# Second attention layer: new interleaving of the pipelined steps, and different waits ahead of the max-score and score matmuls

A Trainium2 kernel in raw Bass, reviewed for correctness before it was run.

## The reference

~~~python
import numpy as np
import jax
import jax.numpy as jnp
def _softmax(x, axis=-1):
    return jax.nn.softmax(x, axis=axis)
def _gelu(x):
    return jax.nn.gelu(x, approximate=True)
def _silu(x):
    return jax.nn.silu(x)
def _sigmoid(x):
    return jax.nn.sigmoid(x)
def _layernorm(x, axis=-1, eps=1e-05):
    m = jnp.mean(x, axis=axis, keepdims=True)
    v = jnp.var(x, axis=axis, keepdims=True)
    return (x - m) / jnp.sqrt(v + eps)
def _scatter_add(tgt, idx, src, axis=0):
    return tgt.at[idx].add(src)
def _segment_sum(src, seg, n):
    return jax.ops.segment_sum(src, seg, n)
kernel_name = 'mk_flamingo_gated_d2_seqx_r4_bbfdb1'
def setup_inputs(seed: int=0):
    np.random.seed(seed)
    _w = jnp.asarray
    def _rec_inputs():
        import jax
        import jax.numpy as jnp
        _rk = jax.random.key(seed)
        x = -0.0002928 + 1 * jax.random.normal(jax.random.fold_in(_rk, 1), (16, 256, 256), jnp.float32)
        _lenS = 256 - jax.random.randint(jax.random.fold_in(_rk, 7), (16,), 0, max(1, 256 // 4) + 1, jnp.int32)
        _lenS2 = 77 - jax.random.randint(jax.random.fold_in(_rk, 8), (16,), 0, max(1, 77 // 4) + 1, jnp.int32)
        _ctx_1024P = jax.random.normal(jax.random.fold_in(_rk, 11), (16, 16, 256), jnp.float32)
        _ctx_1024c = jax.random.dirichlet(jax.random.fold_in(_rk, 511), 0.3 * jnp.ones((16,), jnp.float32), (16, 77))
        _ctx_1024t = jnp.einsum('bsk,bkd->bsd', _ctx_1024c, _ctx_1024P)
        _ctx_1024t = _ctx_1024t * jax.lax.rsqrt(jnp.mean(jnp.square(_ctx_1024t)) + 1e-12) * 0.953939
        ctx_1024 = -0.000191848 + 0.999787 * (_ctx_1024t + 0.3 * jax.random.normal(jax.random.fold_in(_rk, 611), (16, 77, 256), jnp.float32))
        _g = jax.random.normal(jax.random.fold_in(_rk, 9001), (2, 2), jnp.float32)
        _g = jnp.sign(_g) * jnp.maximum(jnp.abs(_g), 1.0) + (_g == 0) * 1.0
        g_xattn = _g[0]
        g_ffn = _g[1]
        return (x, ctx_1024, g_xattn, g_ffn)
    x, ctx_1024, g_xattn, g_ffn = _rec_inputs()
    def _L0_xattn_setup():
        import jax, jax.numpy as jnp
        import numpy as np
        D_MODEL = 256
        NUM_HEADS = 16
        DEPTH = D_MODEL // NUM_HEADS
        key = jax.random.key(seed)
        ks = jax.random.split(key, 10)
        B, T, C = (2, 512, 768)
        s = 1.0 / np.sqrt(D_MODEL)
        inp = {'x': jax.random.normal(ks[0], (B, T, D_MODEL), dtype=jnp.float32), 'context': jax.random.normal(ks[1], (B, C, D_MODEL), dtype=jnp.float32), 'Wq': jax.random.normal(ks[2], (D_MODEL, D_MODEL), dtype=jnp.float32) * s, 'bq': jnp.zeros((D_MODEL,), dtype=jnp.float32), 'Wk': jax.random.normal(ks[3], (D_MODEL, D_MODEL), dtype=jnp.float32) * s, 'bk': jnp.zeros((D_MODEL,), dtype=jnp.float32), 'Wv': jax.random.normal(ks[4], (D_MODEL, D_MODEL), dtype=jnp.float32) * s, 'bv': jnp.zeros((D_MODEL,), dtype=jnp.float32), 'Wo': jax.random.normal(ks[5], (D_MODEL, D_MODEL), dtype=jnp.float32) * s, 'bo': jnp.zeros((D_MODEL,), dtype=jnp.float32)}
        return inp
    _L0_xattn_all = _L0_xattn_setup()
    _L0_xattn_in = {k: v for k, v in _L0_xattn_all.items() if k in ('Wq', 'bq', 'Wk', 'bk', 'Wv', 'bv', 'Wo', 'bo')}
    del _L0_xattn_all
    def _L0_ffn_setup():
        import jax, jax.numpy as jnp
        import numpy as np
        BLOCK = 32
        W_BITS = 4
        ACT_BITS = 16
        def act_qdq(x):
            qmax = 2.0 ** (ACT_BITS - 1) - 1.0
            scale = jnp.maximum(jnp.max(jnp.abs(x)) / qmax, 1e-12)
            return jnp.clip(jnp.round(x / scale), -qmax - 1.0, qmax) * scale
        def fixed_qdq_u16(x):
            scale = 1.0 / 65536.0
            return jnp.clip(jnp.round(x / scale), 0.0, 65535.0) * scale
        def lpbq_dequant(w):
            O, I = w.shape
            qmax = 2.0 ** (W_BITS - 1) - 1.0
            wb = w.reshape(O, I // BLOCK, BLOCK)
            s = jnp.maximum(jnp.max(jnp.abs(wb), axis=-1, keepdims=True) / qmax, 1e-12)
            wq = jnp.clip(jnp.round(wb / s), -qmax - 1.0, qmax) * s
            return wq.reshape(O, I)
        key = jax.random.key(seed)
        k1, k2, k3, k4 = jax.random.split(key, 4)
        B, S, H, I = (2, 1024, 256, 768)
        x = jax.random.normal(k1, (B, S, H), jnp.float32)
        w_gate = jax.random.normal(k2, (I, H), jnp.float32) * 0.02
        w_up = jax.random.normal(k3, (I, H), jnp.float32) * 0.02
        w_down = jax.random.normal(k4, (H, I), jnp.float32) * 0.02
        return {'x': x, 'w_gate': w_gate, 'w_up': w_up, 'w_down': w_down}
    _L0_ffn_all = _L0_ffn_setup()
    _L0_ffn_in = {k: v for k, v in _L0_ffn_all.items() if k in ('w_gate', 'w_up', 'w_down')}
    del _L0_ffn_all
    def _L1_xattn_setup():
        import jax, jax.numpy as jnp
        import numpy as np
        B, N, M = (2, 512, 512)
        Q_DIM = 256
        HEADS = 8
        DIM_HEAD = 64
        INNER = HEADS * DIM_HEAD
        key = jax.random.key(seed)
        ks = jax.random.split(key, 7)
        s_in = 1.0 / np.sqrt(Q_DIM)
        s_out = 1.0 / np.sqrt(INNER)
        return {'x': jax.random.normal(ks[0], (B, N, Q_DIM), dtype=jnp.float32), 'context': jax.random.normal(ks[1], (B, M, Q_DIM), dtype=jnp.float32), 'Wq': jax.random.normal(ks[2], (Q_DIM, INNER), dtype=jnp.float32) * s_in, 'Wk': jax.random.normal(ks[3], (Q_DIM, INNER), dtype=jnp.float32) * s_in, 'Wv': jax.random.normal(ks[4], (Q_DIM, INNER), dtype=jnp.float32) * s_in, 'Wo': jax.random.normal(ks[5], (INNER, Q_DIM), dtype=jnp.float32) * s_out, 'bo': jax.random.normal(ks[6], (Q_DIM,), dtype=jnp.float32) * 0.01}
    _L1_xattn_all = _L1_xattn_setup()
    _L1_xattn_in = {k: v for k, v in _L1_xattn_all.items() if k in ('Wq', 'Wk', 'Wv', 'Wo', 'bo')}
    del _L1_xattn_all
    def _L1_ffn_setup():
        import jax, jax.numpy as jnp
        import numpy as np
        D_MODEL = 256
        EXPANSION = 4
        D_HIDDEN = D_MODEL * EXPANSION
        NUM_STAGES = int(np.log2(D_HIDDEN))
        def butterfly(y, weights, dim):
            lead = y.shape[:-1]
            for stage in range(weights.shape[0]):
                s = 2 ** stage
                nb = dim // (2 * s)
                yr = y.reshape(*lead, nb, 2, s)
                a = yr[..., 0, :]
                b = yr[..., 1, :]
                w = weights[stage].reshape(nb, s, 2, 2)
                na = w[..., 0, 0] * a + w[..., 0, 1] * b
                nb2 = w[..., 1, 0] * a + w[..., 1, 1] * b
                y = jnp.stack([na, nb2], axis=-2).reshape(*lead, dim)
            return y
        key = jax.random.key(seed)
        ks = jax.random.split(key, 6)
        B, S = (4, 512)
        x = jax.random.normal(ks[0], (B, S, D_MODEL), jnp.float32)
        W_exp = jax.random.normal(ks[1], (D_MODEL, D_HIDDEN), jnp.float32) * 0.02
        b_exp = jnp.zeros((D_HIDDEN,), jnp.float32)
        up_weights = jax.random.normal(ks[2], (NUM_STAGES, D_HIDDEN // 2, 2, 2), jnp.float32) * 0.02
        up_bias = jnp.zeros((D_HIDDEN,), jnp.float32)
        down_weights = jax.random.normal(ks[3], (NUM_STAGES, D_HIDDEN // 2, 2, 2), jnp.float32) * 0.02
        W_con = jax.random.normal(ks[4], (D_HIDDEN, D_MODEL), jnp.float32) * 0.02
        b_con = jnp.zeros((D_MODEL,), jnp.float32)
        down_bias = jnp.zeros((D_MODEL,), jnp.float32)
        return dict(x=x, W_exp=W_exp, b_exp=b_exp, up_weights=up_weights, up_bias=up_bias, down_weights=down_weights, W_con=W_con, b_con=b_con, down_bias=down_bias)
    _L1_ffn_all = _L1_ffn_setup()
    _L1_ffn_in = {k: v for k, v in _L1_ffn_all.items() if k in ('W_exp', 'b_exp', 'up_weights', 'up_bias', 'down_weights', 'W_con', 'b_con', 'down_bias')}
    del _L1_ffn_all
    return {'x': x, 'ctx_1024': ctx_1024, 'g_xattn': g_xattn, 'g_ffn': g_ffn, 'L0_xattn_Wq': _L0_xattn_in['Wq'], 'L0_xattn_bq': _L0_xattn_in['bq'], 'L0_xattn_Wk': _L0_xattn_in['Wk'], 'L0_xattn_bk': _L0_xattn_in['bk'], 'L0_xattn_Wv': _L0_xattn_in['Wv'], 'L0_xattn_bv': _L0_xattn_in['bv'], 'L0_xattn_Wo': _L0_xattn_in['Wo'], 'L0_xattn_bo': _L0_xattn_in['bo'], 'L0_ffn_w_gate': _L0_ffn_in['w_gate'], 'L0_ffn_w_up': _L0_ffn_in['w_up'], 'L0_ffn_w_down': _L0_ffn_in['w_down'], 'L1_xattn_Wq': _L1_xattn_in['Wq'], 'L1_xattn_Wk': _L1_xattn_in['Wk'], 'L1_xattn_Wv': _L1_xattn_in['Wv'], 'L1_xattn_Wo': _L1_xattn_in['Wo'], 'L1_xattn_bo': _L1_xattn_in['bo'], 'L1_ffn_W_exp': _L1_ffn_in['W_exp'], 'L1_ffn_b_exp': _L1_ffn_in['b_exp'], 'L1_ffn_up_weights': _L1_ffn_in['up_weights'], 'L1_ffn_up_bias': _L1_ffn_in['up_bias'], 'L1_ffn_down_weights': _L1_ffn_in['down_weights'], 'L1_ffn_W_con': _L1_ffn_in['W_con'], 'L1_ffn_b_con': _L1_ffn_in['b_con'], 'L1_ffn_down_bias': _L1_ffn_in['down_bias']}
def reference(x, ctx_1024, g_xattn, g_ffn, L0_xattn_Wq, L0_xattn_bq, L0_xattn_Wk, L0_xattn_bk, L0_xattn_Wv, L0_xattn_bv, L0_xattn_Wo, L0_xattn_bo, L0_ffn_w_gate, L0_ffn_w_up, L0_ffn_w_down, L1_xattn_Wq, L1_xattn_Wk, L1_xattn_Wv, L1_xattn_Wo, L1_xattn_bo, L1_ffn_W_exp, L1_ffn_b_exp, L1_ffn_up_weights, L1_ffn_up_bias, L1_ffn_down_weights, L1_ffn_W_con, L1_ffn_b_con, L1_ffn_down_bias):
    import jax
    import jax.numpy as jnp
    def _L0_xattn_ref(x, context, Wq, bq, Wk, bk, Wv, bv, Wo, bo):
        import jax, jax.numpy as jnp
        import numpy as np
        D_MODEL = 256
        NUM_HEADS = 16
        DEPTH = D_MODEL // NUM_HEADS
        B, T, D = x.shape
        C = context.shape[1]
        H, d = (NUM_HEADS, DEPTH)
        q = x @ Wq.T + bq
        k = context @ Wk.T + bk
        v = context @ Wv.T + bv
        q = q.reshape(B, T, H, d).transpose(0, 2, 1, 3)
        k = k.reshape(B, C, H, d).transpose(0, 2, 1, 3)
        v = v.reshape(B, C, H, d).transpose(0, 2, 1, 3)
        scores = jnp.einsum('bhtd,bhcd->bhtc', q, k) / jnp.sqrt(jnp.asarray(d, x.dtype))
        attn = jax.nn.softmax(scores, axis=-1)
        out = jnp.einsum('bhtc,bhcd->bhtd', attn, v)
        out = out.transpose(0, 2, 1, 3).reshape(B, T, D)
        return out @ Wo.T + bo
    def _L0_ffn_ref(x, w_gate, w_up, w_down):
        import jax, jax.numpy as jnp
        import numpy as np
        BLOCK = 32
        W_BITS = 4
        ACT_BITS = 16
        def act_qdq(x):
            qmax = 2.0 ** (ACT_BITS - 1) - 1.0
            scale = jnp.maximum(jnp.max(jnp.abs(x)) / qmax, 1e-12)
            return jnp.clip(jnp.round(x / scale), -qmax - 1.0, qmax) * scale
        def fixed_qdq_u16(x):
            scale = 1.0 / 65536.0
            return jnp.clip(jnp.round(x / scale), 0.0, 65535.0) * scale
        def lpbq_dequant(w):
            O, I = w.shape
            qmax = 2.0 ** (W_BITS - 1) - 1.0
            wb = w.reshape(O, I // BLOCK, BLOCK)
            s = jnp.maximum(jnp.max(jnp.abs(wb), axis=-1, keepdims=True) / qmax, 1e-12)
            wq = jnp.clip(jnp.round(wb / s), -qmax - 1.0, qmax) * s
            return wq.reshape(O, I)
        x = act_qdq(x)
        up = act_qdq(x @ lpbq_dequant(w_up).T)
        gate = act_qdq(x @ lpbq_dequant(w_gate).T)
        sig = fixed_qdq_u16(jax.nn.sigmoid(gate))
        gate = act_qdq(gate * sig)
        o = act_qdq(gate * up)
        return o @ lpbq_dequant(w_down).T
    def _L1_xattn_ref(x, context, Wq, Wk, Wv, Wo, bo):
        import jax, jax.numpy as jnp
        import numpy as np
        B, N, M = (2, 512, 512)
        Q_DIM = 256
        HEADS = 8
        DIM_HEAD = 64
        INNER = HEADS * DIM_HEAD
        scale = DIM_HEAD ** (-0.5)
        def split_heads(t):
            b, n, _ = t.shape
            return t.reshape(b, n, HEADS, DIM_HEAD).transpose(0, 2, 1, 3)
        q = split_heads(x @ Wq)
        k = split_heads(context @ Wk)
        v = split_heads(context @ Wv)
        sim = jnp.einsum('bhid,bhjd->bhij', q, k) * scale
        attn = jax.nn.softmax(sim, axis=-1)
        out = jnp.einsum('bhij,bhjd->bhid', attn, v)
        out = out.transpose(0, 2, 1, 3).reshape(x.shape[0], x.shape[1], INNER)
        return out @ Wo + bo
    def _L1_ffn_ref(x, W_exp, b_exp, up_weights, up_bias, down_weights, W_con, b_con, down_bias):
        import jax, jax.numpy as jnp
        import numpy as np
        D_MODEL = 256
        EXPANSION = 4
        D_HIDDEN = D_MODEL * EXPANSION
        NUM_STAGES = int(np.log2(D_HIDDEN))
        def butterfly(y, weights, dim):
            lead = y.shape[:-1]
            for stage in range(weights.shape[0]):
                s = 2 ** stage
                nb = dim // (2 * s)
                yr = y.reshape(*lead, nb, 2, s)
                a = yr[..., 0, :]
                b = yr[..., 1, :]
                w = weights[stage].reshape(nb, s, 2, 2)
                na = w[..., 0, 0] * a + w[..., 0, 1] * b
                nb2 = w[..., 1, 0] * a + w[..., 1, 1] * b
                y = jnp.stack([na, nb2], axis=-2).reshape(*lead, dim)
            return y
        h = jnp.einsum('bsd,dh->bsh', x, W_exp) + b_exp
        h = butterfly(h, up_weights, D_HIDDEN)
        h = jax.nn.gelu(h + up_bias, approximate=False)
        h = butterfly(h, down_weights, D_HIDDEN)
        y = jnp.einsum('bsh,hd->bsd', h, W_con) + b_con
        return y + down_bias
    x = x + jnp.tanh(g_xattn[0]) * _L0_xattn_ref(_layernorm(x, axis=-1), ctx_1024, L0_xattn_Wq, L0_xattn_bq, L0_xattn_Wk, L0_xattn_bk, L0_xattn_Wv, L0_xattn_bv, L0_xattn_Wo, L0_xattn_bo)
    x = x + jnp.tanh(g_ffn[0]) * _L0_ffn_ref(_layernorm(x, axis=-1), L0_ffn_w_gate, L0_ffn_w_up, L0_ffn_w_down)
    x = x + jnp.tanh(g_xattn[1]) * _L1_xattn_ref(_layernorm(x, axis=-1), ctx_1024, L1_xattn_Wq, L1_xattn_Wk, L1_xattn_Wv, L1_xattn_Wo, L1_xattn_bo)
    x = x + jnp.tanh(g_ffn[1]) * _L1_ffn_ref(_layernorm(x, axis=-1), L1_ffn_W_exp, L1_ffn_b_exp, L1_ffn_up_weights, L1_ffn_up_bias, L1_ffn_down_weights, L1_ffn_W_con, L1_ffn_b_con, L1_ffn_down_bias)
    return x
_drawn_inputs = setup_inputs
def setup_inputs(seed=0):
    import zlib
    import numpy as np
    out = dict(_drawn_inputs(seed))
    spreads = {'g_ffn': (-1.0, 0.6),
     'L0_xattn_bq': (0.0, 0.511),
     'L0_xattn_bk': (0.0, 0.8),
     'L0_xattn_bv': (0.0, 0.1),
     'L0_xattn_bo': (0.0, 0.1),
     'L1_ffn_b_exp': (0.0, 0.1),
     'L1_ffn_up_bias': (0.0, 0.1),
     'L1_ffn_b_con': (0.0, 0.1),
     'L1_ffn_down_bias': (0.0, 0.1)}
    factors = {'L0_ffn_w_gate': 2.923, 'L0_ffn_w_up': 2.786, 'L0_ffn_w_down': 2.779, 'L1_xattn_bo': 7.066}
    for name, (base, spread) in spreads.items():
        noise = np.random.default_rng([zlib.crc32(name.encode()), seed]).standard_normal(out[name].shape)
        drawn = base * np.exp(spread * noise) if base else spread * noise
        out[name] = jnp.asarray(drawn.astype(out[name].dtype))
    for name, factor in factors.items():
        out[name] = (out[name] * factor).astype(out[name].dtype)
    return out
~~~

## The kernel before

This version passed the check below.

Parts that the change does not touch are left out, as marked.

~~~python
from contextlib import ExitStack
import concourse.bass as bass
from concourse import mybir
F32 = mybir.dt.float32
F32R = mybir.dt.float32r
I16 = mybir.dt.int16
U16 = mybir.dt.uint16
ALU = mybir.AluOpType
ACT = mybir.ActivationFunctionType
AX = mybir.AxisListType
RMAX = bass.bass_isa.ReduceOp.max
P = 128
D = 256
DC = D // P
B = 16
T = 256
TT = T // P
S = 77
NT = B * TT
LN_EPS = 1e-5
BLOCK = 32
ACT_MAX = 32767.0
TINY = 1e-12
GT = 512
# ... lines 25 to 33 left out
def attention(nc, env, layer, heads, inner, wqkv, wo, bq, bk, bv, gbias, gate, ctx_t, x_in):
    d = inner // heads
    C = inner // P
    HPC = P // d
    HP = heads // 2
    NP = C // 2
    NG = TT * heads // 4
    DV = d + 1
    SCALE = float(d) ** -0.5
# ... lines 43 to 47 left out
    NMX = len(mx_banks)
# ... lines 49 to 54 left out
    with ctx:
        def sb(name, shape, dt=F32):
            return ctx.enter_context(nc.sbuf_tensor(f"a{layer}_{name}", shape, dt))
        def sem(name):
            sems.append(nc.alloc_semaphore(f"a{layer}_{name}"))
# ... lines 60 to 76 left out
        with setup:
            def tmp(name, shape, dt=F32):
                return setup.enter_context(nc.sbuf_tensor(f"a{layer}_{name}", shape, dt))
# ... lines 80 to 92 left out
            KN = [(0, 412), (412, 410), (822, 410)]
            KJ = [(c, n0, n) for c in range(C) for n0, n in KN]
            N_SMALL = 4 + (3 if first else 0)
# ... lines 96 to 138 left out
                dve.wait_ge(o_rounded, 1)
                dve.tensor_tensor(wo_lo[:], wo_raw[:], wo_hi[:].bitcast(F32), ALU.subtract)
                dve.wait_ge(g_done, 1)
                dve.tensor_scalar(gb[:], bo_raw[:], tg[:, 0:1], None, ALU.mult)
                for n, (c, n0, nn) in enumerate(KJ):
                    dve.wait_ge(k_rounded, n + 1)
                    bias = bqk[:, 1, c:c + 1] if first else 0.0
                    dve.scalar_tensor_tensor(
                        out=k_lo[:, c, n0:n0 + nn], in0=(T0, T1)[n % 2][:, 0:nn], scalar=bias,
                        in1=k_hi[:, c, n0:n0 + nn].bitcast(F32), op0=ALU.add, op1=ALU.subtract,
                    ).then_inc(k_done, 1)
                dve.wait_ge(v_cleared, 2)
                for b in range(B):
                    dve.wait_ge(v_sum, b + 1)
                    src = (S0, S1)[b % 2][0:S, 0:inner].rearrange("p (h v) -> p h v", h=heads)
                    dst = values[0:S, b, :, 0:d]
                    if first:
                        dve.tensor_tensor(dst, src, bv_all[0:S, :].rearrange("p (h v) -> p h v", h=heads),
                                          ALU.add).then_inc(v_done, 1)
                    else:
                        dve.tensor_copy(dst, src).then_inc(v_done, 1)
            @block.tensor
            def _(pe):
                pe.wait_ge(w_split, 1)
                pe.wait_ge(c_split, 1)
                for n, (c, n0, nn) in enumerate(KJ):
                    if n >= 2:
                        pe.wait_ge(k_done, n - 1)
                    for kc in range(DC):
                        cols = slice(inner + c * P, inner + (c + 1) * P)
                        last = three_passes(nc, (T0, T1)[n % 2][:, 0:nn], w_hi[:, kc, cols], w_lo[:, kc, cols],
                                            c_hi[:, kc, n0:n0 + nn], c_lo[:, kc, n0:n0 + nn],
                                            kc == 0, kc == DC - 1)
                    last.then_inc(k_sum, 1)
                for b in range(B):
                    if b >= 2:
                        pe.wait_ge(v_done, b - 1)
                    for kc in range(DC):
                        last = three_passes(nc, (S0, S1)[b % 2][0:S, 0:inner],
                                            c_hi[:, kc, b * S:(b + 1) * S], c_lo[:, kc, b * S:(b + 1) * S],
                                            w_hi[:, kc, 2 * inner:3 * inner], w_lo[:, kc, 2 * inner:3 * inner],
                                            kc == 0, kc == DC - 1)
                    last.then_inc(v_sum, 1)
        mv = sb("mv", [P, TT, 2])
        bn = sb("bn", [P, TT, 6])
        var = sb("var", [P, TT])
        rstd = sb("rstd", [P, TT])
        xn = sb("xn", [P, TT, D])
        xt_hi = sb("xt_hi", [P, DC, T], F32R)
        xt_lo = sb("xt_lo", [P, DC, T], F32R)
        q_hi = sb("q_hi", [P, 2, C, T], F32R)
        q_lo = sb("q_lo", [P, 2, C, T], F32R)
        kb_hi = sb("kb_hi", [P, 2, C, HPC, S], F32R)
        kb_lo = sb("kb_lo", [P, 2, C, HPC, S], F32R)
        maxima = sb("maxima", [P, TT, heads])
        mt = sb("mt", [P, 2, T], F32R)
        prob = sb("prob", [P, 2, 2, T])
        rden = sb("rden", [P, TT, heads])
        att = sb("att", [P, TT, inner])
        at_hi = sb("at_hi", [P, C, T], F32R)
        at_lo = sb("at_lo", [P, C, T], F32R)
        mv2 = sb("mv2", [P, TT, 2])
        bn2 = sb("bn2", [P, TT, 6])
        var2 = sb("var2", [P, TT])
        xn2 = sb("xn2", [P, TT, D])
        x_loaded = [sem("x_loaded0"), sem("x_loaded1")]
        cleared = sem("cleared")
        passed = sem("passed")
        ln_bn, ln_stats, ln_eps, ln_rstd, ln_xn, biased = (sem(x) for x in (
            "ln_bn", "ln_stats", "ln_eps", "ln_rstd", "ln_xn", "biased"))
        xt_ready, xt_rounded, xt_split = sem("xt_ready"), sem("xt_rounded"), sem("xt_split")
        q_ready, q_rounded, q_split = sem("q_ready"), sem("q_rounded"), sem("q_split")
        kb_ready = sem("kb_ready")
        mx_scores, mx_taken, mt_ready, mt_copied = (sem(x) for x in (
            "mx_scores", "mx_taken", "mt_ready", "mt_copied"))
        scores, probs, outs = sem("scores"), sem("probs"), sem("outs")
        den_ready, att_ready = sem("den_ready"), sem("att_ready")
        at_ready, at_rounded, at_split = sem("at_ready"), sem("at_rounded"), sem("at_split")
        proj_ready, x_updated = sem("proj_ready"), sem("x_updated")
        n_bn, n_stats, n_eps, n_rstd, n_xn, n_max = (sem(x) for x in (
            "n_bn", "n_stats", "n_eps", "n_rstd", "n_xn", "n_max"))
        if HP == 8:
            SLOT = ("norm s0 xt s1 p0 kb q0 s2 p1 at0 ln s3 p2 mx0 mx1 proj xn s4 p3 mx2 mx3 st1 s5 p4 mx4 mx5 "
                    "s6 p5 mx6 mx7 s7 p6 mt st2 p7").split()
        else:
            SLOT = ("norm s0 xt s1 p0 q0 at0 kb s2 p1 q1 at1 ln mx0 mx1 s3 p2 mx2 mx3 xn proj mt p3").split()
        FRONT = {"kb", "xt", "mt"} | {f"q{n}" for n in range(NP)} | {f"mx{n}" for n in range(NG)}
        BACK = {"norm", "proj", "st1", "st2"} | {f"at{n}" for n in range(NP)}
        def slots(eng, step):
            def slot(b, par, pre=True, front=True, middle=True, back=True):
                for what in SLOT:
                    if what in ("ln", "xn"):
                        if pre:
                            step(what, b + 2, par)
                    elif what in FRONT:
                        if front:
                            step(what, b + 1, 1 - par)
                    elif what in BACK:
                        if back:
                            step(what, b - 1, 1 - par)
                    elif middle:
                        step(what, b, par)
            slot(-2, 0, front=False, middle=False, back=False)
            slot(-1, 1, middle=False, back=False)
            slot(0, 0, back=False)
            with eng.Fori(0, (B - 4) // 2) as j:
                slot(j * 2 + 1, 1)
                slot(j * 2 + 2, 0)
            slot(B - 3, 1)
            slot(B - 2, 0, pre=False)
            slot(B - 1, 1, pre=False, front=False)
            slot(B, 0, pre=False, front=False, middle=False)
        block = ctx.enter_context(nc.Block())
        @block.sync
        def _(sp):
            if first:
                def load(b, par):
                    sp.dma_start(xres[:, bass.ds(b * TT, TT), :],
                                 x_in[bass.ds(b * T, T), :].rearrange("(t p) d -> p t d", p=P),
                                 ).then_inc(x_loaded[par], 16)
                load(0, 0)
                load(1, 1)
                with sp.Fori(1, B // 2) as j:
                    for par in range(2):
                        sp.wait_ge(x_loaded[par], j * 16)
                        load(j * 2 + par, par)
        @block.gpsimd
        def _(pool):
            pool.memset(mt[:].bitcast(F32), 0.0).then_inc(cleared, 1)
            pool.memset(prob[:], 0.0).then_inc(cleared, 1)
            def step(what, b, par):
                if what == "ln":
                    pool.wait_ge(ln_stats, b + 1)
                    pool.tensor_tensor(var[:], mv[:, :, 1], eps[:], ALU.add).then_inc(ln_eps, 1)
                    pool.wait_ge(ln_eps, b + 1)
                    pool.tensor_tensor(rstd[:], var[:], minus_half[:], ALU.pow).then_inc(ln_rstd, 1)
                    pool.wait_ge(ln_xn, b + 1)
                    for t in range(TT):
                        x = xres[:, bass.ds(b * TT + t, 1), :].rearrange("p o d -> p (o d)")
                        last = pool.tensor_tensor(x, x, gb[:], ALU.add)
                    last.then_inc(biased, 1)
                elif what == "st1" and first:
                    pool.wait_ge(n_stats, b + 1)
                    pool.tensor_tensor(var2[:], mv2[:, :, 1], eps[:], ALU.add).then_inc(n_eps, 1)
                    pool.wait_ge(n_eps, b + 1)
                    pool.tensor_tensor(env["rstd_all"][:, bass.ds(b * TT, TT)], var2[:], minus_half[:],
                                       ALU.pow).then_inc(n_rstd, 1)
            slots(pool, step)
        @block.scalar
        def _(act):
            act.wait_ge(cleared, 2)
            def step(what, b, par):
                if what == "xt":
                    act.wait_ge(xt_ready, b + 1)
                    act.activation(xt_hi[:], T0[:, :], ACT.Copy).then_inc(xt_rounded, 1)
                elif what[0] == "q":
                    n = int(what[1])
                    act.wait_ge(q_ready, b * NP + n + 1)
                    src = (T0, X0)[n]
                    for c in range(2):
                        bias = bqk[:, 0, 2 * n + c:2 * n + c + 1] if first else 0.0
                        last = act.activation(q_hi[:, par, 2 * n + c, :], src[:, c * T:(c + 1) * T],
                                              ACT.Identity, bias=bias)
                    last.then_inc(q_rounded, 1)
                elif what == "mt":
                    act.wait_ge(mt_ready, b + 1)
                    act.activation(mt[0:heads, par, :], T0[0:heads, 0:T], ACT.Copy).then_inc(mt_copied, 1)
                elif what[0] == "s" and what[1] != "t":
                    n = int(what[1])
                    act.wait_ge(scores, b * HP + n + 1)
                    if not (isinstance(b, int) and b == 0 and n < 2):
# ... lines 310 to 312 left out
                elif what[:2] == "at":
                    n = int(what[2])
                    act.wait_ge(at_ready, b * NP + n + 1)
                    act.activation(at_hi[:, 2 * n:2 * n + 2, :].rearrange("p a b -> p (a b)"), T1[:, :],
                                   ACT.Copy).then_inc(at_rounded, 1)
            slots(act, step)
        @block.vector
        def _(dve):
# ... lines 321 to 323 left out
            def step(what, b, par):
                if what == "norm":
                    dve.wait_ge(outs, (b + 1) * HP)
                    for t in range(TT):
# ... lines 328 to 344 left out
                    last.then_inc(att_ready, 1)
                elif what == "ln":
                    if first:
                        if isinstance(b, int):
# ... lines 349 to 359 left out
                    last.then_inc(ln_stats, 1)
                elif what == "xn":
                    dve.wait_ge(ln_rstd, b + 1)
                    for t in range(TT):
                        last = dve.tensor_scalar(xn[:, t, :], xtile(b, t), mv[:, t, 0:1], rstd[:, t:t + 1],
                                                 ALU.subtract, ALU.mult)
                    last.then_inc(ln_xn, 1)
                elif what == "kb":
                    for full, masked in ((k_hi, kb_hi), (k_lo, kb_lo)):
                        for c in range(C):
# ... lines 370 to 374 left out
                    last.then_inc(kb_ready, 1)
                elif what == "xt":
                    dve.wait_ge(xt_rounded, b + 1)
                    dve.tensor_tensor(xt_lo[:].rearrange("p a b -> p (a b)"), T0[:, :],
                                      xt_hi[:].rearrange("p a b -> p (a b)").bitcast(F32),
                                      ALU.subtract).then_inc(xt_split, 1)
                elif what[0] == "q":
                    n = int(what[1])
                    dve.wait_ge(q_rounded, b * NP + n + 1)
                    src = (T0, X0)[n]
                    for c in range(2):
                        bias = bqk[:, 0, 2 * n + c:2 * n + c + 1] if first else 0.0
                        last = dve.scalar_tensor_tensor(
                            out=q_lo[:, par, 2 * n + c, :], in0=src[:, c * T:(c + 1) * T], scalar=bias,
                            in1=q_hi[:, par, 2 * n + c, :].bitcast(F32), op0=ALU.add, op1=ALU.subtract)
                    last.then_inc(q_split, 1)
                elif what[:2] == "mx":
                    g = int(what[2])
                    t, h0 = g // (NG // TT), 4 * (g % (NG // TT))
                    dve.wait_ge(mx_scores, b * NG + g + 1)
                    dve.tensor_reduce(maxima[:, t, h0:h0 + 4],
                                      mx_banks[g % NMX][:, 0:4 * S].rearrange("p (h s) -> p h s", s=S),
                                      AX.X, ALU.max).then_inc(mx_taken, 1)
                elif what[:2] == "at":
                    n = int(what[2])
                    dve.wait_ge(at_rounded, b * NP + n + 1)
                    dve.tensor_tensor(at_lo[:, 2 * n:2 * n + 2, :].rearrange("p a b -> p (a b)"), T1[:, :],
                                      at_hi[:, 2 * n:2 * n + 2, :].rearrange("p a b -> p (a b)").bitcast(F32),
                                      ALU.subtract).then_inc(at_split, 1)
                elif what == "proj":
                    dve.wait_ge(proj_ready, b + 1)
                    dve.wait_ge(biased, b + 1)
                    for t in range(TT):
                        x = xtile(b, t)
                        last = dve.scalar_tensor_tensor(out=x, in0=T1[:, t * D:(t + 1) * D], scalar=tg[:, 0:1],
                                                        in1=x, op0=ALU.mult, op1=ALU.add)
                    last.then_inc(x_updated, 1)
                elif what == "st1" and first:
                    dve.wait_ge(x_updated, b + 2)
                    dve.sem_inc(passed, 1)
                    for t in range(TT):
                        last = dve.bn_stats(bn2[:, t, :], xtile(b, t))
                    last.then_inc(n_bn, 1)
                    dve.wait_ge(n_bn, b + 1)
                    dve.sem_inc(passed, 1)
                    for t in range(TT):
                        last = dve.bn_aggr(mv2[:, t, :], bn2[:, t, :])
                    last.then_inc(n_stats, 1)
                elif what == "st2" and first:
                    dve.wait_ge(n_rstd, b + 1)
                    dve.tensor_copy(env["mean_all"][:, bass.ds(b * TT, TT)], mv2[:, :, 0])
                    for t in range(TT):
                        last = dve.tensor_scalar(xn2[:, t, :], xtile(b, t), mv2[:, t, 0:1],
                                                 env["rstd_all"][:, bass.ds(b * TT + t, 1)],
                                                 ALU.subtract, ALU.mult)
                    last.then_inc(n_xn, 1)
                    dve.wait_ge(n_xn, b + 1)
                    dve.tensor_reduce(env["amax_x"][:, bass.ds(b, 1)],
                                      xn2[:].rearrange("p t d -> p (t d)"), AX.X, ALU.max,
                                      apply_absolute_value=True).then_inc(n_max, 1)
            slots(dve, step)
        @block.tensor
        def _(pe):
            def step(what, b, par):
                if what == "xt":
                    pe.wait_ge(ln_xn, b + 1)
                    pe.wait_ge(mt_copied, b)
                    for c in range(DC):
                        for t in range(TT):
                            last = pe.transpose(T0[:, c * T + t * P:c * T + (t + 1) * P],
                                                xn[:, t, c * P:(c + 1) * P], ident[:])
                    last.then_inc(xt_ready, 1)
                elif what[0] == "q":
                    n = int(what[1])
                    pe.wait_ge(xt_split, b + 1)
                    for c in range(2):
                        cols = slice((2 * n + c) * P, (2 * n + c + 1) * P)
                        for kc in range(DC):
                            last = three_passes(nc, (T0, X0)[n][:, c * T:(c + 1) * T],
                                                w_hi[:, kc, cols], w_lo[:, kc, cols],
                                                xt_hi[:, kc, :], xt_lo[:, kc, :], kc == 0, kc == DC - 1)
                    last.then_inc(q_ready, 1)
                elif what[:2] == "mx":
                    g = int(what[2])
                    t, h0 = g // (NG // TT), 4 * (g % (NG // TT))
                    if g == 0:
                        pe.wait_ge(kb_ready, b + 1)
                        pe.wait_ge(q_split, (b + 1) * NP)
                    if not (isinstance(b, int) and b == 0 and g < NMX):
                        pe.wait_ge(mx_taken, b * NG + g + 1 - NMX)
                    per = min(4, HPC)
                    for h in range(h0, h0 + 4, per):
                        c, r = h // HPC, h % HPC
                        last = pe.matmul(mx_banks[g % NMX][:, (h - h0) * S:(h - h0 + per) * S],
                                         q_hi[:, par, c, t * P:(t + 1) * P],
                                         kb_hi[:, par, c, r:r + per, :].rearrange("p a b -> p (a b)"),
                                         start=True, stop=True)
                    last.then_inc(mx_scores, 1)
                elif what == "mt":
                    pe.wait_ge(mx_taken, (b + 1) * NG)
                    for t in range(TT):
                        last = pe.transpose(T0[0:heads, t * P:(t + 1) * P], maxima[:, t, :], ident[:])
                    last.then_inc(mt_ready, 1)
                elif what[0] == "s" and what[1] != "t":
                    n = int(what[1])
                    if n == 0:
                        pe.wait_ge(mt_copied, b + 1)
                    if not (isinstance(b, int) and b == 0 and n < 2):
                        pe.wait_ge(probs, b * HP + n - 1)
                    for hh in range(2):
                        h = 2 * n + hh
                        c, r = h // HPC, h % HPC
                        out = (S0, S1)[n % 2][0:S, hh * T:(hh + 1) * T]
                        three_passes(nc, out, kb_hi[:, par, c, r, :], kb_lo[:, par, c, r, :],
                                     q_hi[:, par, c, :], q_lo[:, par, c, :], True, False)
                        last = pe.matmul(out, pick[:, h, 0:S], mt[:, par, :], start=False, stop=True)
                    last.then_inc(scores, 1)
                elif what[0] == "p" and what != "proj":
                    n = int(what[1])
                    pe.wait_ge(probs, b * HP + n + 1)
                    if n == 0:
                        pe.wait_ge(att_ready, b)
                    for hh in range(2):
                        h = 2 * n + hh
                        for t in range(TT):
                            v = values[:, bass.ds(b, 1), h, :].rearrange("p o v -> p (o v)")
                            last = pe.matmul(out_of(t, h), prob[:, n % 2, hh, t * P:(t + 1) * P], v,
                                             start=True, stop=True)
                    last.then_inc(outs, 1)
                elif what[:2] == "at":
                    n = int(what[2])
                    pe.wait_ge(att_ready, b + 1)
                    if n == 0:
                        pe.wait_ge(x_updated, b + 1)
                    else:
                        pe.wait_ge(at_split, b * NP + n)
                    for c in range(2):
                        for t in range(TT):
                            cols = slice((2 * n + c) * P, (2 * n + c + 1) * P)
                            last = pe.transpose(T1[:, c * T + t * P:c * T + (t + 1) * P], att[:, t, cols],
                                                ident[:])
                    last.then_inc(at_ready, 1)
                elif what == "proj":
                    pe.wait_ge(at_split, (b + 1) * NP)
                    for t in range(TT):
                        for c in range(C):
                            last = three_passes(nc, T1[:, t * D:(t + 1) * D],
                                                at_hi[:, c, t * P:(t + 1) * P], at_lo[:, c, t * P:(t + 1) * P],
                                                wo_hi[:, c, :], wo_lo[:, c, :], c == 0, c == C - 1)
                    last.then_inc(proj_ready, 1)
            slots(pe, step)
    free_semaphores(nc, sems)
def quantised_ffn(nc, env, w_up, w_gate, w_down, gate, butterfly):
    bf = butterfly
    xres, banks, ident = env["xres"], env["banks"], env["ident"]
    T0, T1, X0, X1, S0, S1, O0, O1 = banks
    FT = HID0 // P
    G = NT * P // GT
    GTT = GT // P
    sems = []
    ctx = ExitStack()
    with ctx:
        def sb(name, shape, dt=F32):
            return ctx.enter_context(nc.sbuf_tensor(f"f0_{name}", shape, dt))
        def sem(name):
            sems.append(nc.alloc_semaphore(f"f0_{name}"))
            return sems[-1]
        scales = sb("scales", [P, 5])
        codes = sb("codes", [P, 5])
        small = sb("small", [P, 4])
        unit = sb("unit", [P, 5])
        tg = sb("tg", [P, 1])
        amax = sb("amax", [P, 2, G, FT])
        SX, SG, SU, S2, SO = range(5)
        d_hi = sb("d_hi", [P, FT, D], F32R)
        d_lo = sb("d_lo", [P, FT, D], F32R)
        hid = sb("hid", [P, FT, NT * P])
        HT = HID1 // P
        TOP = HT.bit_length() - 1
        LOW = P.bit_length() - 1
        top_coef = sb("top_coef", [P, 2, TOP, 2, HT])
        low_coef = sb("low_coef", [P, 2, LOW, 2, HT])
        wide = ExitStack()
        w_hi = wide.enter_context(nc.sbuf_tensor("f0_w_hi", [P, 2, DC, HID0], F32R))
        w_lo = wide.enter_context(nc.sbuf_tensor("f0_w_lo", [P, 2, DC, HID0], F32R))
        def scale_steps(dve, k, done, at):
            dve.tensor_scalar(small[:, 2:3], small[:, 0:1], unit[:, k:k + 1], 1.0 / ACT_MAX,
                              ALU.mult, ALU.mult).then_inc(done, 1)
            dve.wait_ge(done, at + 1)
            dve.tensor_scalar(scales[:, k:k + 1], small[:, 2:3], TINY, None, ALU.max).then_inc(done, 1)
            dve.wait_ge(done, at + 2)
            dve.reciprocal(small[:, 3:4], scales[:, k:k + 1]).then_inc(done, 1)
            dve.wait_ge(done, at + 3)
# ... lines 568 to 583 left out
        with ExitStack() as setup:
            W = 3 * FT * D
            NB = W // BLOCK
            raw = setup.enter_context(nc.sbuf_tensor("f0_raw", [P, 3 * FT, D], F32))
            wcode = setup.enter_context(nc.sbuf_tensor("f0_wcode", [P, W], I16))
            wval = raw
            bs = setup.enter_context(nc.sbuf_tensor("f0_bs", [P, 3, NB], F32))
# ... lines 591 to 659 left out
        with wide, ExitStack() as ph:
            def tmp(name, shape, dt=F32):
                return ph.enter_context(nc.sbuf_tensor(f"f0_{name}", shape, dt))
            xn = tmp("xn", [P, GTT, D])
            xcode = tmp("xcode", [P, GTT, D], I16)
            xt_hi = tmp("xt_hi", [P, 2, DC, GT], F32R)
            xt_lo = tmp("xt_lo", [P, 2, DC, GT], F32R)
            NU = 3
# ... lines 668 to 673 left out
            M = 2 * FT
            HW = D // 2
# ... lines 676 to 680 left out
            def slots(eng, step):
                def slot(g, par, front=True, back=True):
                    for n in range(M):
                        if front and n == 1:
                            step("ln", 0, g + 1, 1 - par)
                        if front and n == 5:
                            step("x", 0, g + 1, 1 - par)
# ... lines 688 to 696 left out
            def _(dve):
                def step(what, n, g, par):
                    if what == "ln":
                        for t in range(GTT):
                            last = dve.tensor_scalar(
                                xn[:, t, :], xres[:, bass.ds(g * GTT + t, 1), :].rearrange("p o d -> p (o d)"),
                                env["mean_all"][:, bass.ds(g * GTT + t, 1)],
                                env["rstd_all"][:, bass.ds(g * GTT + t, 1)], ALU.subtract, ALU.mult)
                        last.then_inc(x_normed, 1)
                        dve.wait_ge(x_normed, g + 1)
                        dve.tensor_scalar(xcode[:], xn[:], codes[:, SX:SX + 1], None, ALU.mult).then_inc(x_coded, 1)
                        dve.wait_ge(x_coded, g + 1)
                        dve.tensor_copy(xn[:], xcode[:]).then_inc(x_float, 1)
                    elif what == "x":
                        for c in range(DC):
# ... lines 712 to 720 left out
            def _(pe):
                def step(what, n, g, par):
                    if what == "x":
                        pe.wait_ge(x_float, g + 1)
                        for c in range(DC):
                            pe.wait_ge(xt_split, g * DC)
                            for t in range(GTT):
                                last = pe.transpose((T0, T1)[c][:, t * P:(t + 1) * P],
                                                    xn[:, t, c * P:(c + 1) * P], ident[:])
                            last.then_inc(xt_ready, 1)
                    elif what == "m":
# ... lines 732 to 785 left out
        NCH = 12
        CW = FT * NT * P // NCH
# ... lines 788 to 791 left out
        with ExitStack() as ph:
            b_own = ph.enter_context(nc.sbuf_tensor("f0_b_own", [P, 2, HT, P], F32))
            b_cross = ph.enter_context(nc.sbuf_tensor("f0_b_cross", [P, 2, HT, P], F32))
            flip = ph.enter_context(nc.sbuf_tensor("f0_flip", [P, 2, P], F32))
            first_flip = ph.enter_context(nc.sbuf_tensor("f0_first_flip", [P, 2, P], F32))
# ... lines 797 to 801 left out
            gcode = ph.enter_context(nc.sbuf_tensor("f0_gcode", [P, 2, CW], I16))
            sig = ph.enter_context(nc.sbuf_tensor("f0_sig", [P, 2, CW], F32))
            scode = ph.enter_context(nc.sbuf_tensor("f0_scode", [P, CW], U16))
# ... lines 805 to 904 left out
        with ExitStack() as ph:
            NR = 3
            ubuf = ph.enter_context(nc.sbuf_tensor("f0_uback", [P, NR, CW], F32))
            ucode = ph.enter_context(nc.sbuf_tensor("f0_ucode", [P, 2, CW], I16))
            gcode = ph.enter_context(nc.sbuf_tensor("f0_g2code", [P, CW], I16))
# ... lines 910 to 912 left out
            y = ph.enter_context(nc.sbuf_tensor("f0_y", [P, HT, D + 1], F32))
            z = ph.enter_context(nc.sbuf_tensor("f0_z2", [P, HT * (D + 1)], F32))
            z_tiles = z[:, 0:HT * D].rearrange("p (t d) -> p t d", d=D)
            y_own = z[:].rearrange("p (t d) -> p t d", d=D + 1)
            y_pair = ph.enter_context(nc.sbuf_tensor("f0_y_pair", [P, HT, (D + 1) // 2 + 1], F32))
# ... lines 918 to 1011 left out
        with ExitStack() as ph:
            ocode = ph.enter_context(nc.sbuf_tensor("f0_ocode", [P, FT, T], I16))
            o_hi = ph.enter_context(nc.sbuf_tensor("f0_o_hi", [P, 2, FT, T], F32R))
            o_lo = ph.enter_context(nc.sbuf_tensor("f0_o_lo", [P, 2, FT, T], F32R))
            back = ph.enter_context(nc.sbuf_tensor("f0_back", [P, 1], F32))
# ... lines 1017 to 1088 left out
def butterfly_ffn(nc, env, w1_dram, w2_dram, up_bias, out_bias, gate, out):
    xres, banks, ident = env["xres"], env["banks"], env["ident"]
    T0, T1, X0, X1, S0, S1, O0, O1 = banks
    HT = HID1 // P
    G = NT * P // GT
    GTT = GT // P
    sems = []
    ctx = ExitStack()
    with ctx:
        def sb(name, shape, dt=F32):
            return ctx.enter_context(nc.sbuf_tensor(f"f1_{name}", shape, dt))
        def sem(name):
            sems.append(nc.alloc_semaphore(f"f1_{name}"))
# ... lines 1102 to 1111 left out
        with ExitStack() as setup:
            def tmp(name, shape, dt=F32):
                return setup.enter_context(nc.sbuf_tensor(f"f1_{name}", shape, dt))
# ... lines 1115 to 1120 left out
            TURNS = [(c, t0) for c in range(DC) for t0 in range(0, HT, 4)]
# ... lines 1122 to 1166 left out
        rstd = sb("rstd", [P, GTT])
        xn = sb("xn", [P, GTT, D])
        xt_hi = sb("xt_hi", [P, 2, DC, GT], F32R)
        xt_lo = sb("xt_lo", [P, 2, DC, GT], F32R)
# ... lines 1171 to 1181 left out
        def slots(eng, step):
            def slot(g, par, front=True, middle=True, back=True):
                for m in range(HT):
                    if front and m == 1:
                        step("ln", 0, g + 2, par)
                    if front and m == 6:
                        step("x", 0, g + 2, par)
# ... lines 1189 to 1204 left out
        def _(dve):
            def xtile(g, t):
                return xres[:, bass.ds(g * GTT + t, 1), :].rearrange("p o d -> p (o d)")
            def step(what, n, g, par):
                if what == "ln":
                    for t in range(GTT):
                        last = dve.bn_stats(bn[:, t, :], xtile(g, t))
# ... lines 1212 to 1218 left out
                    for t in range(GTT):
                        last = dve.tensor_scalar(xn[:, t, :], xtile(g, t), mv[:, t, 0:1], rstd[:, t:t + 1],
                                                 ALU.subtract, ALU.mult)
                    last.then_inc(ln_xn, 1)
# ... lines 1223 to 1267 left out
        def _(pe):
            def step(what, n, g, par):
                if what == "x":
                    pe.wait_ge(ln_xn, g + 1)
                    pe.wait_ge(xt_split, g * DC)
                    for c in range(DC):
                        for t in range(GTT):
                            last = pe.transpose((T0, T1)[c][:, t * P:(t + 1) * P], xn[:, t, c * P:(c + 1) * P],
                                                ident[:])
                        last.then_inc(xt_ready, 1)
# ... lines 1278 to 1305 left out
def build(nc, a, out):
    with ExitStack() as ctx:
        env = {"banks": [ctx.enter_context(nc.psum_tensor(f"bank{n}", [P, 512], F32)) for n in range(8)],
               "u_dram": nc.dram_tensor("u_spill", (P, HID0 // P, NT * P), F32, kind="Internal").ap()}
        butterfly = {name: a[name] for name in ("top_coef", "low_coef", "flips", "w_con", "w_exp_t")}
        butterfly["w1_dram"] = nc.dram_tensor("w1_spill", (P, HID1 // P, D + 1), F32, kind="Internal").ap()
        butterfly["w2_dram"] = nc.dram_tensor("w2_spill", (P, HID1 // P, D), F32, kind="Internal").ap()
        for name, shape in (("xres", [P, NT, D]), ("ident", [P, P]), ("mean_all", [P, NT]),
                            ("rstd_all", [P, NT]), ("amax_x", [P, B])):
            env[name] = ctx.enter_context(nc.sbuf_tensor(name, shape, F32))
        for layer in range(2):
            env[f"mask{layer}"], env[f"pick{layer}"] = a[f"mask{layer}"], a[f"pick{layer}"]
        ident_in = ctx.enter_context(nc.semaphore("ident_in"))
# ... lines 1319 to 1330 left out
def kernel(**inputs):
# ... lines 1332 to 1348 left out
    LOW = P.bit_length() - 1
# ... lines 1350 to 1389 left out
    for name, x in arrays.items():
        feed[f"in_{name}"] = np.ascontiguousarray(x)
        args[name] = nc.dram_tensor(f"in_{name}", x.shape, mybir.dt.from_np(x.dtype), kind="ExternalInput").ap()
    out = nc.dram_tensor("out_x", (NT * P, D), F32, kind="ExternalOutput").ap()
# ... lines 1394 to 1397 left out
~~~

## The change

The change reorders the software-pipelined slot of the eight-head attention layer, so that key masking comes early and the four max-score groups are spread among the score, probability and projection steps. The max-score matmuls use only the rounded high part of the queries, so they now start once `q_rounded` is reached. The wait for the low part, `q_split`, moves to the first three-pass score matmul, the first matmul that reads `q_lo`. The aim is to keep the tensor engine busy while the vector engine computes the query residual.

~~~diff
--- before.py
+++ after.py
@@ -220,9 +220,9 @@
         if HP == 8:
             SLOT = ("norm s0 xt s1 p0 kb q0 s2 p1 at0 ln s3 p2 mx0 mx1 proj xn s4 p3 mx2 mx3 st1 s5 p4 mx4 mx5 "
                     "s6 p5 mx6 mx7 s7 p6 mt st2 p7").split()
         else:
-            SLOT = ("norm s0 xt s1 p0 q0 at0 kb s2 p1 q1 at1 ln mx0 mx1 s3 p2 mx2 mx3 xn proj mt p3").split()
+            SLOT = ("norm s0 xt kb s1 p0 q0 at0 s2 p1 q1 at1 mx0 s3 mx1 p2 mx2 proj ln mx3 p3 xn mt").split()
         FRONT = {"kb", "xt", "mt"} | {f"q{n}" for n in range(NP)} | {f"mx{n}" for n in range(NG)}
         BACK = {"norm", "proj", "st1", "st2"} | {f"at{n}" for n in range(NP)}
         def slots(eng, step):
             def slot(b, par, pre=True, front=True, middle=True, back=True):
@@ -458,9 +458,9 @@
                     g = int(what[2])
                     t, h0 = g // (NG // TT), 4 * (g % (NG // TT))
                     if g == 0:
                         pe.wait_ge(kb_ready, b + 1)
-                        pe.wait_ge(q_split, (b + 1) * NP)
+                        pe.wait_ge(q_rounded, (b + 1) * NP)
                     if not (isinstance(b, int) and b == 0 and g < NMX):
                         pe.wait_ge(mx_taken, b * NG + g + 1 - NMX)
                     per = min(4, HPC)
                     for h in range(h0, h0 + 4, per):
@@ -478,8 +478,9 @@
                 elif what[0] == "s" and what[1] != "t":
                     n = int(what[1])
                     if n == 0:
                         pe.wait_ge(mt_copied, b + 1)
+                        pe.wait_ge(q_split, (b + 1) * NP)
                     if not (isinstance(b, int) and b == 0 and n < 2):
                         pe.wait_ge(probs, b * HP + n - 1)
                     for hh in range(2):
                         h = 2 * n + hh
~~~

## The check

The check is the build for the chip, then a run in the instruction-level simulator with its race detector on. The run must end, and the outputs must be finite and agree with the reference within bounds. The ways it can end:

A. it passes
B. a data race: two accesses to the same memory (SBUF, PSUM or DRAM) that nothing orders, a PSUM bank conflict among them
C. a semaphore race: a wait that different increments can meet, or an increment or clear that is not ordered with a wait and can change what the wait sees
D. deadlock or hang: instructions wait on each other for ever, whether the build finds the cycle, the simulator stops, or the run times out
E. NaN or inf turns up in an output or on the way
F. wrong values: finite, but they differ from the reference by more than the check allows
G. a read of memory that was never written or still holds another tile's data, or an access out of bounds
H. the build refuses the kernel: no space, an operand or instruction that the hardware rules do not allow, or a check of the builder such as low-precision accumulation
I. the chip stops the program with an error

## The review, before the run

Layer 1 has d=64, C=4, HPC=2, HP=4, NP=2, NG=4 and DV=65.

**Operands of the moved waits: safe.**
- The `mx` matmul reads `q_hi` and `kb_hi`. ACT's `q_rounded` at (b+1)*2 covers both `q_hi` halves, and `kb_ready` covers the masks.
- `q_lo` is first read in `s0`, which now waits `q_split` at (b+1)*2. Those increments come from the previous slot. For b=15 the wait is 32, and slot 14 supplies it.
- ACT's next overwrite of the same `q_hi` parity follows a later `q_ready`. PE issues that after the `s0` that waited for `q_split`, so DVE's read of `q_hi` is finished.

**PSUM behind the moved wait: least trusted.** `q_split` also said that DVE had finished reading the query banks. DVE's split has `in0=src[:, c * T:(c + 1) * T]` with `src = (T0, X0)[n]`, and it starts on the same `q_rounded` that now releases `mx0`.

The definition of `mx_banks` is not shown, so the banks must be counted.
- Outputs need 2*8*65 = 1040 columns, more than O0 and O1 hold (1024). A third bank is needed, most naturally X1.
- S0/S1 rotate scores, and T1 holds `at` and `proj`.
- That leaves X0, perhaps with T0, for `mx_banks`. X0 holds `q1`.

With X0, PE runs `q1 at1 mx0`. After `q_rounded` reaches 2, DVE executes two `scalar_tensor_tensor` reads of X0 while PE writes `mx_banks[0][:, 0:4*S]`, columns 0 to 307, into it.

No other wait closes this:
- `kb_ready` comes from a DVE step before `q0`.
- `mx_taken` at g=0 refers to the previous batch, or is skipped for b=0.
- `at1` waits `at_split` for `at0`, which precedes `q1` on DVE.
- In slot -1 there is no `at` at all, so the pair is already exposed at b=0.

If T0 were the bank, slot -1 would leave the `q0` split equally unordered.

This is a write against a read of the same bytes, and also a bank conflict. The Trainium skill's "PSUM — Partial Sum Buffer" page says two engines must be kept apart per bank and quadrant, and that the hardware does not arbitrate.

**If X1 is shared by `mx` and late outputs.** The old order ended `mt p3`, and `mt` waits `mx_taken` for all four groups. The new order runs `mx3 p3 xn mt`, so `p3` no longer follows that wait. Sharing X1 between the two would race there.

One layout escapes: `mx` alone in X1, with the `p3` outputs in X0. Then `mx1`'s `mx_taken` wait orders the split before `p3`.

**Layer 0.** `q0` is in T0 and the outputs fit O0/O1 at 272 columns each. `mx` presumably uses X0/X1, so the weaker wait is harmless. `mt` reuses T0 only after `mx_taken`, which follows the split on DVE.

**Rest of the new order: safe.**
- `kb` moved earlier. It still follows `norm`, whose `outs` wait proves that the previous readers of that parity, `s3` and `mx`, are done.
- `xn` is rewritten after DVE's `xt`, which follows PE's transposes through `xt_rounded`.
- `proj` before `ln` touches batch b-1 against b+2. Its `biased` wait refers to an earlier slot.
- `mv` and `rstd` keep `ln` before `xn`. Pool blocks on `ln_xn`, which DVE reaches after `ln_rstd`.
- `maxima` is rewritten only after later `mx_scores`, which PE issues after `mt`.
- X0 is reused by the next `q1` after `xt_split`, which DVE raises after `mx3`.
- Apart from Pool's wait for `ln_xn`, all waits refer to the same step or to steps earlier in the common order, so no cycle appears. `q_rounded` has one incrementing engine.
- Shapes, dtypes, allocations and arithmetic are unchanged.

Chances: A 0.12, B 0.80, C 0.01, D 0.02, E 0.01, F 0.02, G 0.01, H 0.005, I 0.005.

Forecast: B

## The result

The version failed with a data race.

~~~text
PsumBankConflict: PSUM bank conflict (core 0): PE WRITE(bank2) and the earlier DVE READ(bank2) both use PSUM bank 2, partitions 0-31, and nothing orders them: the earlier instruction is DVE instruction #1000 and engine PE is only synchronized with DVE instructions through #996. Two engines may not access one 2048-byte PSUM bank within the same 32-partition quadrant at the same time, reads included and whether or not their bytes overlap (here partitions 0-127 on DVE and 0-127 on PE): the bank is one single-ported RAM per partition and the hardware does not arbitrate. On trn2 the NEFF runs to completion and NRT reports TRAINIUM_NC_ERROR_TYPE_PSUM_COLLISION (NRT_EXEC_COMPLETED_WITH_ERR, code 1004), a colliding read can return corrupted data and a colliding Activation or DVE write is mostly dropped; measured for every pairing of a PE write, an Activation read or write and a DVE read or write in one block, clean across quadrants and across banks. Order the two with a semaphore wait, or put them on different banks. (neuron-cc's scheduler fences such pairs, in a pass concourse does not run; Tile serializes the accesses to each PSUM bank.)
Prior Instruction I-5726 : DVE TensorScalarPtr out=[dt.float32r@a1_q_lo_set+768:[[2048, 128], [1, 256]]] in=[dt.float32@bank2_set+256:[[512, 128], [1, 256]], 0, dt.float32@a1_q_hi_set+768:[[2048, 128], [1, 256]]] op0=AluOpType.add reverse0=False op1=AluOpType.subtract reverse1=False apply_transpose=False is_tensor_scalar_addr=False is_scalar_tensor_tensor=True is_tensor_tensor_scan=False negate_second_output=False  update:S[a1_q_split]++1
Current Instruction I-6225 :  PE Matmult wait:S[a1_q_rounded]>=2 out=[dt.float32@bank2_set:[[512, 128], [1, 154]]] in=[dt.float32r@a1_kb_hi_set:[[1232, 128], [1, 154]], dt.float32r@a1_q_hi_set:[[2048, 128], [1, 128]]] start_tensor_calc=True stop_tensor_calc=True tile_size=(128, 128) tile_position=(0, 0) 
~~~

## The repair

A later version passed the same check. Against the failing version:

~~~diff
--- before.py
+++ after.py
@@ -453,19 +453,19 @@
                             last = three_passes(nc, (T0, X0)[n][:, c * T:(c + 1) * T],
                                                 w_hi[:, kc, cols], w_lo[:, kc, cols],
                                                 xt_hi[:, kc, :], xt_lo[:, kc, :], kc == 0, kc == DC - 1)
                     last.then_inc(q_ready, 1)
                 elif what[:2] == "mx":
                     g = int(what[2])
                     t, h0 = g // (NG // TT), 4 * (g % (NG // TT))
                     if g == 0:
                         pe.wait_ge(kb_ready, b + 1)
-                        pe.wait_ge(q_rounded, (b + 1) * NP)
+                        pe.wait_ge(q_split, (b + 1) * NP)
                     if not (isinstance(b, int) and b == 0 and g < NMX):
                         pe.wait_ge(mx_taken, b * NG + g + 1 - NMX)
                     per = min(4, HPC)
                     for h in range(h0, h0 + 4, per):
                         c, r = h // HPC, h % HPC
                         last = pe.matmul(mx_banks[g % NMX][:, (h - h0) * S:(h - h0 + per) * S],
                                          q_hi[:, par, c, t * P:(t + 1) * P],
                                          kb_hi[:, par, c, r:r + per, :].rearrange("p a b -> p (a b)"),
                                          start=True, stop=True)
@@ -473,19 +473,18 @@
                 elif what == "mt":
                     pe.wait_ge(mx_taken, (b + 1) * NG)
                     for t in range(TT):
                         last = pe.transpose(T0[0:heads, t * P:(t + 1) * P], maxima[:, t, :], ident[:])
                     last.then_inc(mt_ready, 1)
                 elif what[0] == "s" and what[1] != "t":
                     n = int(what[1])
                     if n == 0:
                         pe.wait_ge(mt_copied, b + 1)
-                        pe.wait_ge(q_split, (b + 1) * NP)
                     if not (isinstance(b, int) and b == 0 and n < 2):
                         pe.wait_ge(probs, b * HP + n - 1)
                     for hh in range(2):
                         h = 2 * n + hh
                         c, r = h // HPC, h % HPC
                         out = (S0, S1)[n % 2][0:S, hh * T:(hh + 1) * T]
                         three_passes(nc, out, kb_hi[:, par, c, r, :], kb_lo[:, par, c, r, :],
                                      q_hi[:, par, c, :], q_lo[:, par, c, :], True, False)
                         last = pe.matmul(out, pick[:, h, 0:S], mt[:, par, :], start=False, stop=True)
~~~

## Which parts matter

Each of these was run through the same check:

- only the part of the repair at lines 462 to 462 (from `pe.wait_ge(q_rounded, (b + 1) * NP)`) of the failing version: passed the check
- only the part of the repair at lines 482 to 482 (from `pe.wait_ge(q_split, (b + 1) * NP)`) of the failing version: failed with a data race, as before

## Why

The fault is the weakened wait at the first max-score group, `pe.wait_ge(q_rounded, (b + 1) * NP)`. `q_rounded` covers that matmul's `q_hi` operand, and `kb_ready` covers `kb_hi`, but neither covers the bank it writes.

The message identifies both accesses. `banks` is unpacked as T0, T1, X0, and so on, so bank2 is X0. The earlier instruction reads `bank2_set+256` and writes `a1_q_lo_set+768`. A row of `q_lo` is [2, C, T] = [2, 4, 256], so offset 768 is parity 0, chunk 3. That is the second half of step `q1`, the DVE split with `src = (T0, X0)[n]` and n = 1. It carries the increment `S[a1_q_split]++1`.

The current instruction is a PE matmul with `wait:S[a1_q_rounded]>=2`. With NP = 2, (b + 1) * NP = 2 means b = 0, so this is `mx0` issued in the call `slot(-1, 1, middle=False, back=False)`. Its operands start at offset 0 of `kb_hi` and `q_hi`. It writes 2 * 77 = 154 columns of X0, which shows that `mx_banks[0]` in this layer is X0.

The order of events is as follows:
- PE computes `q1` into X0 and raises `q_ready`.
- ACT rounds both halves into `q_hi` and raises `q_rounded` to 2.
- DVE, in step `q1`, waits for that same count and then reads X0 twice to form `q_lo`.
- PE at `mx0` also waits for that count and then writes X0.

Both engines are released by one event, and nothing puts DVE's read before PE's write.

No other wait helps:
- `kb_ready` is raised before `q0` on DVE.
- `mx_taken` is skipped for b = 0 with g < NMX.
- Back steps do not run in this slot, so `at1` is absent.

PE is therefore synchronized with DVE only through #996, short of #1000. The reported pair touches columns 256–511 and 0–153, so the conflict is in the bank, not in shared bytes. The second matmul of `mx0` writes columns 154–307, which do overlap that read.

In the version before, the wait was on `q_split`, and DVE raises that only after the split. That wait did more than cover `q_hi` and `q_lo`: it handed X0 from the query projection to the max scores.

The repair line `pe.wait_ge(q_split, (b + 1) * NP)` in the `mx` step restores that edge. It is a cure. The increment the wait needs sits on the very DVE read that conflicted, and the count is right for every batch: two increments per batch, (b + 1) * 2 awaited. The run of that part alone passed.

The other part of the repair deletes the `q_split` wait before `s0`. Alone, it left the race as before. With the first part in place that wait is redundant, because PE has already waited for the same count at `mx0`. Keeping or deleting it makes no difference to the check.

The reordered `SLOT` string is untouched by the repair and remains in the passing version, so the new order is not the fault.

The run stopped at its first report. The code leaves later batches open in the same way: `mx_taken` at g = 0 refers to the previous batch, and `at1` waits only for `att_ready` and an `at_split`, both raised before `q1`. No run shows those batches separately. The full contents of `mx_banks` in either layer are also not printed.

## On a chip

Yes, whenever the two accesses overlap in time, which is likely because one semaphore count releases both. The Trainium skill's "PSUM — Partial Sum Buffer" page says that a TensorE write beside a VectorE read of one bank and quadrant ends with status 1004 and can return wrong read data, even at disjoint columns. Here that would corrupt `q_lo` and so the scores; this rests on that page, the code and the tool message, and no chip run is shown.

## The review in hindsight

The review named the fault and the letter. The deciding step was to ask what else the moved wait had been ordering: "`q_split` also said that DVE had finished reading the query banks." It then followed the DVE split back to `src = (T0, X0)[n]` and saw that the same `q_rounded` count releases both engines.

`mx_banks` was not printed, so the review counted output columns, 2*8*65 = 1040, to argue that X0 was probably a max-score bank. The message confirms X0 for group 0. The review also went through the other waits one by one, and it was right that slot -1 exposes the pair at b = 0.

Its conditional worry about X1 shared with late outputs does not arise: the new order stayed in the version that passed.

The review spoke of "a write against a read of the same bytes", which holds for the group as a whole, columns 0–307 against DVE's two reads of 0–511. The flagged pair is disjoint, columns 0–153 against 256–511. The overlap comes with other pairs, such as the second matmul of the group. The conclusion does not depend on this, since the review also named the bank conflict.

## What to carry to other kernels

When a wait is weakened because the consumer needs only an earlier product, list everything the old wait ordered, including the last read of the buffer that the consumer is about to overwrite. Check the output bank of a matmul as carefully as its operands: here the operands were ready while another engine still read that bank. For PSUM, compare whole banks per quadrant, since the reported pair did not share a column.
